# DLRM tower: table ids spread by matmul through idle PSUM, the last picked table split into two column halves, and the tile schedule and warm-up matmuls reordered

A Trainium2 kernel in raw Bass, reviewed for correctness before it was run.

## The reference

~~~python
import numpy as np
import jax
import jax.numpy as jnp
def _softmax(x, axis=-1):
    return jax.nn.softmax(x, axis=axis)
def _gelu(x):
    return jax.nn.gelu(x, approximate=True)
def _silu(x):
    return jax.nn.silu(x)
def _sigmoid(x):
    return jax.nn.sigmoid(x)
def _layernorm(x, axis=-1, eps=1e-05):
    m = jnp.mean(x, axis=axis, keepdims=True)
    v = jnp.var(x, axis=axis, keepdims=True)
    return (x - m) / jnp.sqrt(v + eps)
def _scatter_add(tgt, idx, src, axis=0):
    return tgt.at[idx].add(src)
def _segment_sum(src, seg, n):
    return jax.ops.segment_sum(src, seg, n)
kernel_name = 'mk_dlrm_tower_d1_rec_r8_c52220'
def setup_inputs(seed: int=0):
    np.random.seed(seed)
    _w = jnp.asarray
    def _rec_inputs():
        import jax
        import jax.numpy as jnp
        _tk = jax.random.key(seed)
        ids = jnp.stack([jax.random.randint(jax.random.fold_in(_tk, 200 + f), (512,), 0, v, jnp.int32) for f, v in enumerate([1000, 1000, 1250, 125000, 12500, 12500, 1000, 1000, 12500, 12500, 12500, 12500, 12500, 1250, 12500, 1250, 12500, 1250, 1000, 1000, 1000, 1000, 1000, 1000, 1000, 1000])], axis=1)
        tbl_0 = 0.05 * jax.random.normal(jax.random.fold_in(_tk, 500 + 0), (1000, 128), jnp.float32)
        tbl_1 = 0.05 * jax.random.normal(jax.random.fold_in(_tk, 500 + 1), (1000, 128), jnp.float32)
        tbl_2 = 0.05 * jax.random.normal(jax.random.fold_in(_tk, 500 + 2), (1250, 128), jnp.float32)
        tbl_3 = 0.05 * jax.random.normal(jax.random.fold_in(_tk, 500 + 3), (125000, 128), jnp.float32)
        tbl_4 = 0.05 * jax.random.normal(jax.random.fold_in(_tk, 500 + 4), (12500, 128), jnp.float32)
        tbl_5 = 0.05 * jax.random.normal(jax.random.fold_in(_tk, 500 + 5), (12500, 128), jnp.float32)
        tbl_6 = 0.05 * jax.random.normal(jax.random.fold_in(_tk, 500 + 6), (1000, 128), jnp.float32)
        tbl_7 = 0.05 * jax.random.normal(jax.random.fold_in(_tk, 500 + 7), (1000, 128), jnp.float32)
        tbl_8 = 0.05 * jax.random.normal(jax.random.fold_in(_tk, 500 + 8), (12500, 128), jnp.float32)
        tbl_9 = 0.05 * jax.random.normal(jax.random.fold_in(_tk, 500 + 9), (12500, 128), jnp.float32)
        tbl_10 = 0.05 * jax.random.normal(jax.random.fold_in(_tk, 500 + 10), (12500, 128), jnp.float32)
        tbl_11 = 0.05 * jax.random.normal(jax.random.fold_in(_tk, 500 + 11), (12500, 128), jnp.float32)
        tbl_12 = 0.05 * jax.random.normal(jax.random.fold_in(_tk, 500 + 12), (12500, 128), jnp.float32)
        tbl_13 = 0.05 * jax.random.normal(jax.random.fold_in(_tk, 500 + 13), (1250, 128), jnp.float32)
        tbl_14 = 0.05 * jax.random.normal(jax.random.fold_in(_tk, 500 + 14), (12500, 128), jnp.float32)
        tbl_15 = 0.05 * jax.random.normal(jax.random.fold_in(_tk, 500 + 15), (1250, 128), jnp.float32)
        tbl_16 = 0.05 * jax.random.normal(jax.random.fold_in(_tk, 500 + 16), (12500, 128), jnp.float32)
        tbl_17 = 0.05 * jax.random.normal(jax.random.fold_in(_tk, 500 + 17), (1250, 128), jnp.float32)
        tbl_18 = 0.05 * jax.random.normal(jax.random.fold_in(_tk, 500 + 18), (1000, 128), jnp.float32)
        tbl_19 = 0.05 * jax.random.normal(jax.random.fold_in(_tk, 500 + 19), (1000, 128), jnp.float32)
        tbl_20 = 0.05 * jax.random.normal(jax.random.fold_in(_tk, 500 + 20), (1000, 128), jnp.float32)
        tbl_21 = 0.05 * jax.random.normal(jax.random.fold_in(_tk, 500 + 21), (1000, 128), jnp.float32)
        tbl_22 = 0.05 * jax.random.normal(jax.random.fold_in(_tk, 500 + 22), (1000, 128), jnp.float32)
        tbl_23 = 0.05 * jax.random.normal(jax.random.fold_in(_tk, 500 + 23), (1000, 128), jnp.float32)
        tbl_24 = 0.05 * jax.random.normal(jax.random.fold_in(_tk, 500 + 24), (1000, 128), jnp.float32)
        tbl_25 = 0.05 * jax.random.normal(jax.random.fold_in(_tk, 500 + 25), (1000, 128), jnp.float32)
        _rk = jax.random.fold_in(_tk, 7)
        r_dense_proj = -0.000520686 + 1.00062 * jax.random.normal(jax.random.fold_in(_rk, 101), (512, 128), jnp.float32)
        W_top1 = 0.0405887 * jax.random.normal(jax.random.fold_in(_tk, 801), (607, 512), jnp.float32)
        W_top2 = 0.0441942 * jax.random.normal(jax.random.fold_in(_tk, 802), (512, 256), jnp.float32)
        W_top3 = 0.0625 * jax.random.normal(jax.random.fold_in(_tk, 803), (256, 1), jnp.float32)
        b_top1 = jnp.zeros((512,), jnp.float32)
        b_top2 = jnp.zeros((256,), jnp.float32)
        return (r_dense_proj, ids, tbl_0, tbl_1, tbl_2, tbl_3, tbl_4, tbl_5, tbl_6, tbl_7, tbl_8, tbl_9, tbl_10, tbl_11, tbl_12, tbl_13, tbl_14, tbl_15, tbl_16, tbl_17, tbl_18, tbl_19, tbl_20, tbl_21, tbl_22, tbl_23, tbl_24, tbl_25, W_top1, b_top1, W_top2, b_top2, W_top3)
    r_dense_proj, ids, tbl_0, tbl_1, tbl_2, tbl_3, tbl_4, tbl_5, tbl_6, tbl_7, tbl_8, tbl_9, tbl_10, tbl_11, tbl_12, tbl_13, tbl_14, tbl_15, tbl_16, tbl_17, tbl_18, tbl_19, tbl_20, tbl_21, tbl_22, tbl_23, tbl_24, tbl_25, W_top1, b_top1, W_top2, b_top2, W_top3 = _rec_inputs()
    def _L0_rec_setup():
        import jax, jax.numpy as jnp
        import numpy as np
        key = jax.random.key(seed)
        k1, k2 = jax.random.split(key)
        B, N_SPARSE, D = (2048, 26, 128)
        dense_proj = jax.random.normal(k1, (B, D), dtype=jnp.float32)
        sparse_embs = jax.random.normal(k2, (B, N_SPARSE, D), dtype=jnp.float32)
        return {'dense_proj': dense_proj, 'sparse_embs': sparse_embs}
    _L0_rec_all = _L0_rec_setup()
    _L0_rec_in = {k: v for k, v in _L0_rec_all.items() if k in ()}
    del _L0_rec_all
    return {'r_dense_proj': r_dense_proj, 'ids': ids, 'tbl_0': tbl_0, 'tbl_1': tbl_1, 'tbl_2': tbl_2, 'tbl_3': tbl_3, 'tbl_4': tbl_4, 'tbl_5': tbl_5, 'tbl_6': tbl_6, 'tbl_7': tbl_7, 'tbl_8': tbl_8, 'tbl_9': tbl_9, 'tbl_10': tbl_10, 'tbl_11': tbl_11, 'tbl_12': tbl_12, 'tbl_13': tbl_13, 'tbl_14': tbl_14, 'tbl_15': tbl_15, 'tbl_16': tbl_16, 'tbl_17': tbl_17, 'tbl_18': tbl_18, 'tbl_19': tbl_19, 'tbl_20': tbl_20, 'tbl_21': tbl_21, 'tbl_22': tbl_22, 'tbl_23': tbl_23, 'tbl_24': tbl_24, 'tbl_25': tbl_25, 'W_top1': W_top1, 'b_top1': b_top1, 'W_top2': W_top2, 'b_top2': b_top2, 'W_top3': W_top3}
def reference(r_dense_proj, ids, tbl_0, tbl_1, tbl_2, tbl_3, tbl_4, tbl_5, tbl_6, tbl_7, tbl_8, tbl_9, tbl_10, tbl_11, tbl_12, tbl_13, tbl_14, tbl_15, tbl_16, tbl_17, tbl_18, tbl_19, tbl_20, tbl_21, tbl_22, tbl_23, tbl_24, tbl_25, W_top1, b_top1, W_top2, b_top2, W_top3):
    import jax
    import jax.numpy as jnp
    def _L0_rec_ref(dense_proj, sparse_embs):
        import jax, jax.numpy as jnp
        import numpy as np
        all_vecs = jnp.concatenate([dense_proj[:, None, :], sparse_embs], axis=1)
        n = all_vecs.shape[1]
        interactions = jnp.einsum('bnd,bmd->bnm', all_vecs, all_vecs)
        rows, cols = np.triu_indices(n, k=1)
        interact_flat = interactions[:, rows, cols]
        return jnp.concatenate([dense_proj, interact_flat], axis=1)
    e = jnp.stack([tbl_0[ids[:, 0]], tbl_1[ids[:, 1]], tbl_2[ids[:, 2]], tbl_3[ids[:, 3]], tbl_4[ids[:, 4]], tbl_5[ids[:, 5]], tbl_6[ids[:, 6]], tbl_7[ids[:, 7]], tbl_8[ids[:, 8]], tbl_9[ids[:, 9]], tbl_10[ids[:, 10]], tbl_11[ids[:, 11]], tbl_12[ids[:, 12]], tbl_13[ids[:, 13]], tbl_14[ids[:, 14]], tbl_15[ids[:, 15]], tbl_16[ids[:, 16]], tbl_17[ids[:, 17]], tbl_18[ids[:, 18]], tbl_19[ids[:, 19]], tbl_20[ids[:, 20]], tbl_21[ids[:, 21]], tbl_22[ids[:, 22]], tbl_23[ids[:, 23]], tbl_24[ids[:, 24]], tbl_25[ids[:, 25]]], axis=1)
    z = _L0_rec_ref(r_dense_proj, e)
    z = z.reshape(z.shape[0], -1)
    h = jnp.concatenate([z, r_dense_proj], axis=1)
    h = jnp.maximum(h @ W_top1 + b_top1, 0.0)
    h = jnp.maximum(h @ W_top2 + b_top2, 0.0)
    y = h @ W_top3
    return y
_drawn_inputs = setup_inputs
def setup_inputs(seed=0):
    import zlib
    import numpy as np
    out = dict(_drawn_inputs(seed))
    spreads = {'b_top1': (0.0, 0.1), 'b_top2': (0.0, 0.1)}
    factors = {}
    for name, (base, spread) in spreads.items():
        noise = np.random.default_rng([zlib.crc32(name.encode()), seed]).standard_normal(out[name].shape)
        drawn = base * np.exp(spread * noise) if base else spread * noise
        out[name] = jnp.asarray(drawn.astype(out[name].dtype))
    for name, factor in factors.items():
        out[name] = (out[name] * factor).astype(out[name].dtype)
    return out
~~~

## The kernel before

This version gave wrong values:

~~~text
output 0 (512, 1): relative error 8.394e-02 (under 2e-2 is asked for); farthest at (157, 0): 0.09348902106285095 for 0.2772548794746399
~~~

~~~python
import concourse.bass as bass
from concourse import mybir
from contextlib import ExitStack
BATCH = 512
DIM = 128
TABLES = 26
VECS = TABLES + 1
TILE = 128
TILES = BATCH // TILE
HALF = TILE // 2
Y_TILES = [(0, 2), (2, 3), (3, 4)]
HID1 = 512
HID2 = 256
S1 = HID1 // 128
S2 = HID2 // 128
QUADS = 4
PER_QUAD = HALF // QUADS
CHUNKS = 4
LAYERS = [[(27, 23), (10, 7)],
          [(27, 0), (14, 11)],
          [(27, 4), (19, 15), (4, 0)],
          [(27, 8), (22, 19), (7, 3)]]
PICK_TABLES = [1, 6, 7, 18, 19, 20, 21, 22, 23, 24, 25]
GATHER_TABLES = [f for f in range(TABLES) if f not in PICK_TABLES]
PICKED = len(PICK_TABLES)
GATHERED = len(GATHER_TABLES)
PICK_ROWS = 1000
PER_PART = 8
PICK_PARTS = PICK_ROWS // PER_PART
PIECE = PER_PART // 2
PARTS_A = 112
GROUPS = [(f, min(4, GATHERED - f)) for f in range(0, GATHERED, 4)]
NG = len(GROUPS)
WARM_UPS = 12
TABLE_BUFS = 3
TURNS_AFTER = {1: [(0, 0)], 2: [(0, 1)], 4: [(0, 2)], 5: [(0, 3)], 6: [(1, 0)], 7: [(1, 1)], 9: [(1, 2)], 10: [(1, 3)]}
def turn_by_dve(k):
    return k >= NG * (TILES - 1) and k % 2 == 1
def turns_before(k, by_dve):
    return sum(turn_by_dve(i) == by_dve for i in range(k))
def build_dlrm(nc, a, y_out):
    fp32 = mybir.dt.float32
    fp32r = mybir.dt.float32r
    fp16 = mybir.dt.float16
    bf16 = mybir.dt.bfloat16
    i32 = mybir.dt.int32
    ALU = mybir.AluOpType
    ACT = mybir.ActivationFunctionType
    ctx = ExitStack()
    with ctx:
        def sb(name, shape, dt=fp32):
            return ctx.enter_context(nc.sbuf_tensor(name, shape, dt))
        def bank(name):
            return ctx.enter_context(nc.psum_tensor(name, [128, 512], fp32))
        def two_banks(name):
            return ctx.enter_context(nc.psum_tensor(name, [128, 1024], fp32))
        def sem(name):
            return ctx.enter_context(nc.semaphore(name))
        ids = sb("ids", [128, TILES, GATHERED], i32)
        rows = sb("rows", [128, TILES, GATHERED, DIM])
        vecs = sb("vecs", [128, BATCH, VECS])
        dense = sb("dense", [128, BATCH])
        pairs = sb("pairs", [128, CHUNKS, BATCH])
        w1 = sb("w1", [128, CHUNKS, HID1])
        w1_dense = sb("w1_dense", [128, HID1])
        w1_dense_both = sb("w1_dense_both", [128, 2, HID1])
        w2 = sb("w2", [128, S1, HID2])
        w3 = sb("w3", [128, S2])
        b1 = sb("b1", [128, S1])
        b2 = sb("b2", [128, S2])
        identity = sb("identity", [128, 128])
        h1 = [sb(f"h1_{i}", [128, S1, TILE]) for i in range(2)]
        h2 = sb("h2", [128, S2, BATCH])
        y = sb("y", [1, BATCH])
        minus_first = sb("minus_first", [PICK_PARTS, 1])
        pick_ids = [sb(f"pick_ids{i}", [128, BATCH], i32) for i in range(TABLE_BUFS)]
        offset = [sb(f"offset{i}", [PICK_PARTS, BATCH], fp16) for i in range(2)]
        table = [sb(f"table{i}", [PICK_PARTS, PER_PART, DIM]) for i in range(TABLE_BUFS)]
        table_hi = [sb(f"table_hi{i}", [PICK_PARTS, PER_PART, DIM], fp32r) for i in range(2)]
        table_lo = [sb(f"table_lo{i}", [PICK_PARTS, PER_PART, DIM], fp32r) for i in range(2)]
        act_probe = sb("act_probe", [1, 2])
        blank = sb("blank", [128, 512], bf16)
        onehot = [sb(f"onehot{i}", [PICK_PARTS, PIECE, BATCH], fp32r) for i in range(2)]
        turned = [bank(f"turned{i}") for i in range(2)]
        gram = [two_banks(f"gram{i}") for i in range(2)]
        shared = [bank(f"shared{i}") for i in range(2)]
        y_sum = turned[0][0:1, :]
        ids_in = sem("ids_in")
        minus_first_in = sem("minus_first_in")
        dense_in = sem("dense_in")
        w1_in = sem("w1_in")
        w1_dense_in = sem("w1_dense_in")
        w2_in = sem("w2_in")
        small_in = sem("small_in")
        pick_ids_in = [sem(f"pick_ids_in{i}") for i in range(TABLE_BUFS)]
        table_in = [sem(f"table_in{i}") for i in range(TABLE_BUFS)]
        rows_in = [[sem(f"rows_in{t}_{g}") for g in range(NG)] for t in range(TILES)]
        identity_zero = sem("identity_zero")
        identity_ready = sem("identity_ready")
        pairs_zero = sem("pairs_zero")
        w1_dense_ready = sem("w1_dense_ready")
        dense_placed = sem("dense_placed")
        table_hi_ready = sem("table_hi_ready")
        table_lo_ready = sem("table_lo_ready")
        offset_ready = sem("offset_ready")
        onehot_ready = sem("onehot_ready")
        act_probe_zero = sem("act_probe_zero")
        blank_zero = sem("blank_zero")
        onehot_used = sem("onehot_used")
        picked_placed = sem("picked_placed")
        turned_ready = sem("turned_ready")
        turned_act = sem("turned_act")
        turned_dve = sem("turned_dve")
        gram_ready = sem("gram_ready")
        layer_act = sem("layer_act")
        layer_dve = sem("layer_dve")
        pairs_act = sem("pairs_act")
        pairs_dve = sem("pairs_dve")
        h1_sum_ready = sem("h1_sum_ready")
        h1_ready = sem("h1_ready")
        h2_sum_ready = sem("h2_sum_ready")
        h2_ready = sem("h2_ready")
        y_sum_ready = sem("y_sum_ready")
        y_ready = sem("y_ready")
        y_stored = sem("y_stored")
        block = ctx.enter_context(nc.Block())
        def load_pick_ids(eng, u):
            if u >= TABLE_BUFS:
                eng.wait_ge(offset_ready, u - TABLE_BUFS + 1)
            i = u % TABLE_BUFS
            eng.dma_start(pick_ids[i][:, :], a["pick_ids"][u:u + 1, :].to_broadcast([128, BATCH])
                          ).then_inc(pick_ids_in[i], 16)
        def load_table(eng, u):
            if u >= TABLE_BUFS:
                eng.wait_ge(table_hi_ready, u - TABLE_BUFS + 1)
                eng.wait_ge(table_lo_ready, u - TABLE_BUFS + 1)
            i = u % TABLE_BUFS
            of = a[f"tbl_{PICK_TABLES[u]}"].rearrange("(p r) d -> p r d", r=PER_PART)
            eng.dma_start(table[i][0:PARTS_A, :, :], of[0:PARTS_A]).then_inc(table_in[i], 16)
            eng.dma_start(table[i][PARTS_A:PICK_PARTS, :, :], of[PARTS_A:PICK_PARTS]).then_inc(table_in[i], 16)
        @block.sync
        def _(sp):
            sp.dma_start(ids[:, :, :], a["ids"]).then_inc(ids_in, 16)
            load_table(sp, 0)
            load_pick_ids(sp, 1)
            load_table(sp, 1)
            sp.dma_start(dense[:, :], a["dense_t"]).then_inc(dense_in, 16)
            for u in range(2, PICKED):
                load_pick_ids(sp, u)
                load_table(sp, u)
            sp.dma_start(w1_dense_both[:, :, :], a["w1_dense"]).then_inc(w1_dense_in, 16)
            sp.dma_start(w1[:, :, :], a["w1_pairs"]).then_inc(w1_in, 16)
            sp.dma_start(b1[:, :], a["b1"]).then_inc(small_in, 16)
            sp.dma_start(b2[:, :], a["b2"]).then_inc(small_in, 16)
            sp.dma_start(w3[:, :], a["w3"]).then_inc(small_in, 16)
            sp.dma_start(w2[:, :, :], a["w2"]).then_inc(w2_in, 16)
            sp.wait_ge(y_ready, len(Y_TILES))
            sp.dma_start(y_out, y[:, :]).then_inc(y_stored, 16)
            sp.wait_ge(y_stored, 16)
        @block.gpsimd
        def _(pool):
            nc.gpsimd.memset(identity[:, :], 0.0).then_inc(identity_zero, 1)
            pool.wait_ge(identity_zero, 1)
            nc.gpsimd.affine_select(out=identity[:, :], in_=identity[:, :], compare_op=ALU.not_equal,
                                    fill=1.0, base=0, pattern=[[-1, 128]],
                                    channel_multiplier=1).then_inc(identity_ready, 1)
            pool.wait_ge(ids_in, 16)
            for t in range(TILES):
                for g, (f0, n) in enumerate(GROUPS):
                    for f in range(f0, f0 + n):
                        pool.indirect_dma_start(
                            rows[:, t, f, :], None, a[f"tbl_{GATHER_TABLES[f]}"],
                            bass.IndirectOffsetOnAxis(ids[:, t, f:f + 1], 0)).then_inc(rows_in[t][g], 16)
        @block.tensor
        def _(pe):
            def keep_warm(count, free_bank):
                for _ in range(count):
                    nc.tensor.matmul(free_bank[:, 0:512], blank[:, 0:128], blank[:, :], start=True, stop=True)
            def pick(u):
                if u >= 2:
                    pe.wait_ge(picked_placed, u - 1)
                for c0, part in [(0, 0), (0, 1), (PIECE, 0), (PIECE, 1)]:
                    if c0 == 0:
                        pe.wait_ge((table_hi_ready, table_lo_ready)[part], u + 1)
                    for c in range(c0, c0 + PIECE):
                        if part == 0:
                            pe.wait_ge(onehot_ready, PER_PART * u + c + 1)
                        last = nc.tensor.matmul(shared[u % 2][:, :], (table_hi, table_lo)[part][u % 2][:, c, :],
                                                onehot[c0 // PIECE][:, c - c0, :],
                                                start=c == 0 and part == 0, stop=c == PER_PART - 1 and part == 1)
                    if part == 1:
                        last.then_inc(onehot_used, 1)
            def turn(t, g):
                k = t * NG + g
                f0, n = GROUPS[g]
                pe.wait_ge(rows_in[t][g], 16 * n)
                if k >= 2:
                    by_dve = turn_by_dve(k - 2)
                    pe.wait_ge(turned_dve if by_dve else turned_act, turns_before(k - 1, by_dve))
                for u in range(n):
                    last = nc.tensor.transpose(turned[k % 2][:, u * 128:(u + 1) * 128],
                                               rows[:, t, f0 + u, :], identity[:, :])
                last.then_inc(turned_ready, 1)
            def products(t, half):
                if half == 0:
                    pe.wait_ge(turned_act, turns_before(NG * (t + 1), False))
                    if t == TILES - 1:
                        pe.wait_ge(turned_dve, turns_before(NG * TILES, True))
                    if t == 0:
                        pe.wait_ge(dense_placed, 1)
                        pe.wait_ge(picked_placed, PICKED)
                    if t >= 2:
                        pe.wait_ge(pairs_act, t - 1)
                        pe.wait_ge(pairs_dve, t - 1)
                for i in range(PER_QUAD):
                    for j in range(QUADS):
                        x = vecs[:, t * TILE + half * HALF + PER_QUAD * j + i, :]
                        o0 = half * 512 + i * VECS
                        last = nc.tensor.matmul(gram[t % 2][32 * j:32 * j + VECS, o0:o0 + VECS],
                                                x, x, start=True, stop=True)
                if half == 1:
                    last.then_inc(gram_ready, 1)
            def layer1(t, slices=range(S1)):
                cols = slice(t * TILE, (t + 1) * TILE)
                if t == 0:
                    pe.wait_ge(dense_in, 16)
                    pe.wait_ge(w1_in, 16)
                    pe.wait_ge(w1_dense_ready, 1)
                for s in slices:
                    if s < 2 and t >= 1:
                        pe.wait_ge(h2_ready, S2 * (t - 1) + s + 1)
                    elif s >= 2:
                        pe.wait_ge(h1_ready, S1 * t + s - 1)
                    o = slice(s * 128, (s + 1) * 128)
                    out = shared[s % 2][:, 0:TILE]
                    nc.tensor.matmul(out, w1_dense[:, o], dense[:, cols], start=True, stop=False)
                    if s == 0:
                        pe.wait_ge(pairs_act, t + 1)
                        pe.wait_ge(pairs_dve, t + 1)
                    for c in range(CHUNKS):
                        last = nc.tensor.matmul(out, w1[:, c, o], pairs[:, c, cols],
                                                start=False, stop=c == CHUNKS - 1)
                    last.then_inc(h1_sum_ready, 1)
            def layer2(t):
                if t == 0:
                    pe.wait_ge(w2_in, 16)
                pe.wait_ge(h1_ready, S1 * (t + 1))
                for o in range(S2):
                    for s in range(S1):
                        last = nc.tensor.matmul(shared[o][:, 0:TILE], w2[:, s, o * 128:(o + 1) * 128],
                                                h1[t % 2][:, s, :], start=s == 0, stop=s == S1 - 1)
                    last.then_inc(h2_sum_ready, 1)
            def layer3(k):
                t0, t1 = Y_TILES[k]
                if k == 0:
                    pe.wait_ge(small_in, 48)
                    pe.wait_ge(turned_act, turns_before(NG * TILES, False))
                else:
                    pe.wait_ge(y_ready, k)
                cols = slice(t0 * TILE, t1 * TILE)
                for o in range(S2):
                    pe.wait_ge(h2_ready, S2 * (t1 - 1) + o + 1)
                    last = nc.tensor.matmul(y_sum[:, cols], w3[:, o:o + 1], h2[:, o, cols],
                                            start=o == 0, stop=o == S2 - 1)
                last.then_inc(y_sum_ready, 1)
            pe.wait_ge(blank_zero, 1)
            keep_warm(WARM_UPS, gram[1])
            for u in range(PICKED):
                pick(u)
                if u == 0:
                    pe.wait_ge(identity_ready, 1)
                for t, g in TURNS_AFTER.get(u, []):
                    turn(t, g)
            products(0, 0)
            turn(2, 0)
            products(0, 1)
            keep_warm(2, gram[1])
            products(1, 0)
            turn(2, 1)
            keep_warm(2, gram[1])
            products(1, 1)
            layer1(0, [0, 1])
            turn(2, 2)
            layer1(0, [2, 3])
            turn(2, 3)
            layer2(0)
            products(2, 0)
            layer1(1, [0, 1])
            products(2, 1)
            layer1(1, [2, 3])
            turn(3, 0)
            turn(3, 1)
            layer2(1)
            layer1(2, [0, 1])
            turn(3, 2)
            layer1(2, [2, 3])
            turn(3, 3)
            products(3, 0)
            layer2(2)
            products(3, 1)
            layer3(0)
            keep_warm(2, gram[0])
            layer1(3)
            layer3(1)
            layer2(3)
            layer3(2)
        def put_pairs(copy, t, js, layer, q):
            rows_n, first = LAYERS[q][layer]
            for j in js:
                src = gram[t % 2][32 * j:32 * j + rows_n, :].rearrange("n (h x) -> n h x", h=2)
                src = src[:, :, 0:PER_QUAD * VECS].rearrange("n h (i m) -> n m h i", m=VECS)
                to = pairs[32 * q:32 * q + rows_n, :, t * TILE:(t + 1) * TILE]
                to = to.rearrange("n c (h j i) -> n c h j i", h=2, j=QUADS)
                last = copy(to[:, :, :, j, :], src[:, first:first + CHUNKS, :, :])
            return last
        @block.scalar
        def _(act):
            def place_turned(t, g):
                k = t * NG + g
                f0, n = GROUPS[g]
                act.wait_ge(turned_ready, k + 1)
                nc.scalar.copy(vecs[:, t * TILE:(t + 1) * TILE, 1 + f0:1 + f0 + n].rearrange("d b n -> d n b"),
                               turned[k % 2][:, 0:n * 128].rearrange("d (n b) -> d n b", n=n)
                               ).then_inc(turned_act, 1)
            def find_offset(u):
                act.wait_ge(pick_ids_in[u % TABLE_BUFS], 16 * (u // TABLE_BUFS + 1))
                if u >= 2:
                    act.wait_ge(onehot_ready, PER_PART * (u - 1))
                nc.scalar.activation(offset[u % 2][:, :], pick_ids[u % TABLE_BUFS][0:PICK_PARTS, :], ACT.Identity,
                                     bias=minus_first[:, 0:1]).then_inc(offset_ready, 1)
            def split_table(u):
                act.wait_ge(table_in[u % TABLE_BUFS], 32 * (u // TABLE_BUFS + 1))
                if u >= 2:
                    act.wait_ge(onehot_used, 2 * (u - 1))
                nc.scalar.copy(table_hi[u % 2][:, :, :], table[u % TABLE_BUFS][:, :, :]).then_inc(table_hi_ready, 1)
            def place_picked(u):
                act.wait_ge(onehot_used, 2 * (u + 1))
                nc.scalar.copy(vecs[:, :, 1 + GATHERED + u], shared[u % 2][:, :]).then_inc(picked_placed, 1)
            def pairs_first(t):
                act.wait_ge(gram_ready, t + 1)
                for q in range(QUADS):
                    last = put_pairs(nc.scalar.copy, t, (0, 2), 0, q)
                last.then_inc(layer_act, 1)
            def pairs_second(t):
                act.wait_ge(layer_act, 2 * t + 1)
                put_pairs(nc.scalar.copy, t, (0, 2), 1, 2)
                put_pairs(nc.scalar.copy, t, (0, 2), 1, 3).then_inc(layer_act, 1)
                put_pairs(nc.scalar.copy, t, (0, 2), 1, 0)
                put_pairs(nc.scalar.copy, t, (0, 2), 1, 1)
            def pairs_third(t):
                act.wait_ge(layer_act, 2 * t + 2)
                put_pairs(nc.scalar.copy, t, (0, 2), 2, 2)
                put_pairs(nc.scalar.copy, t, (0, 2), 2, 3).then_inc(pairs_act, 1)
            def relu1(t, slices=range(S1)):
                if t >= 2:
                    act.wait_ge(h2_sum_ready, S2 * (t - 1))
                for s in slices:
                    act.wait_ge(h1_sum_ready, S1 * t + s + 1)
                    nc.scalar.activation(h1[t % 2][:, s, :], shared[s % 2][:, 0:TILE],
                                         ACT.Relu, bias=b1[:, s:s + 1]).then_inc(h1_ready, 1)
            load_pick_ids(act, 0)
            act.dma_start(minus_first[:, :], a["minus_first"]).then_inc(minus_first_in, 16)
            act.wait_ge(act_probe_zero, 1)
            nc.scalar.activation(act_probe[:, 1:2], act_probe[:, 0:1], ACT.Relu)
            split_table(0)
            act.wait_ge(minus_first_in, 16)
            act.wait_ge(offset_ready, 1)
            find_offset(1)
            split_table(1)
            find_offset(2)
            act.wait_ge(dense_in, 16)
            nc.scalar.copy(vecs[:, :, 0], dense[:, :]).then_inc(dense_placed, 1)
            for u in range(PICKED):
                if u + 2 < PICKED:
                    split_table(u + 2)
                place_picked(u)
                if u + 3 < PICKED:
                    find_offset(u + 3)
                for t, g in TURNS_AFTER.get(u, []):
                    place_turned(t, g)
            place_turned(2, 0)
            act.wait_ge(pairs_zero, 1)
            pairs_first(0)
            pairs_second(0)
            pairs_third(0)
            place_turned(2, 1)
            pairs_first(1)
            act.wait_ge(small_in, 48)
            relu1(0, [0, 1])
            place_turned(2, 2)
            pairs_second(1)
            relu1(0, [2, 3])
            place_turned(2, 3)
            pairs_third(1)
            relu1(1, [0, 1])
            pairs_first(2)
            relu1(1, [2, 3])
            pairs_second(2)
            place_turned(3, 0)
            pairs_third(2)
            relu1(2, [0, 1])
            place_turned(3, 2)
            relu1(2, [2, 3])
            pairs_first(3)
            pairs_second(3)
            pairs_third(3)
            relu1(3)
        @block.vector
        def _(dve):
            def relu2(t):
                for o in range(S2):
                    dve.wait_ge(h2_sum_ready, S2 * t + o + 1)
                    nc.vector.tensor_scalar(h2[:, o, t * TILE:(t + 1) * TILE], shared[o][:, 0:TILE],
                                            b2[:, o:o + 1], 0.0, ALU.add, ALU.max).then_inc(h2_ready, 1)
            def place_y(k):
                dve.wait_ge(y_sum_ready, k + 1)
                cols = slice(Y_TILES[k][0] * TILE, Y_TILES[k][1] * TILE)
                nc.vector.tensor_copy(y[:, cols], y_sum[:, cols]).then_inc(y_ready, 1)
            def place_turned(t, g):
                k = t * NG + g
                f0, n = GROUPS[g]
                dve.wait_ge(turned_ready, k + 1)
                nc.vector.tensor_copy(vecs[:, t * TILE:(t + 1) * TILE, 1 + f0:1 + f0 + n].rearrange("d b n -> d n b"),
                                      turned[k % 2][:, 0:n * 128].rearrange("d (n b) -> d n b", n=n)
                                      ).then_inc(turned_dve, 1)
            def place_pairs(t):
                dve.wait_ge(gram_ready, t + 1)
                for q in range(QUADS):
                    last = put_pairs(nc.vector.tensor_copy, t, (1, 3), 0, q)
                last.then_inc(layer_dve, 1)
                dve.wait_ge(layer_dve, 2 * t + 1)
                put_pairs(nc.vector.tensor_copy, t, (1, 3), 1, 2)
                put_pairs(nc.vector.tensor_copy, t, (1, 3), 1, 3).then_inc(layer_dve, 1)
                put_pairs(nc.vector.tensor_copy, t, (1, 3), 1, 0)
                put_pairs(nc.vector.tensor_copy, t, (1, 3), 1, 1)
                dve.wait_ge(layer_dve, 2 * t + 2)
                put_pairs(nc.vector.tensor_copy, t, (1, 3), 2, 2)
                put_pairs(nc.vector.tensor_copy, t, (1, 3), 2, 3).then_inc(pairs_dve, 1)
            def make_low(u):
                dve.wait_ge(table_hi_ready, u + 1)
                if u >= 2:
                    dve.wait_ge(onehot_used, 2 * (u - 1))
                nc.vector.tensor_tensor(table_lo[u % 2][:, :, :], table[u % TABLE_BUFS][:, :, :],
                                        table_hi[u % 2][:, :, :].bitcast(fp32), ALU.subtract
                                        ).then_inc(table_lo_ready, 1)
            def compare(u, half):
                if u >= 1:
                    dve.wait_ge(onehot_used, 2 * (u - 1) + half + 1)
                for k in range(PIECE):
                    nc.vector.tensor_scalar(onehot[half][:, k, :], offset[u % 2][:, :], float(half * PIECE + k),
                                            None, ALU.is_equal).then_inc(onehot_ready, 1)
            nc.vector.memset(blank[:, :], 0.0).then_inc(blank_zero, 1)
            nc.vector.memset(act_probe[:, :], 0.0).then_inc(act_probe_zero, 1)
            nc.vector.memset(pairs[:, :, :], 0.0).then_inc(pairs_zero, 1)
            dve.wait_ge(pick_ids_in[0], 16)
            dve.wait_ge(minus_first_in, 16)
            nc.vector.tensor_scalar(offset[0][:, :], pick_ids[0][0:PICK_PARTS, :], minus_first[:, 0:1], None,
                                    ALU.add).then_inc(offset_ready, 1)
            dve.wait_ge(offset_ready, 1)
            compare(0, 0)
            make_low(0)
            compare(0, 1)
            for u in range(1, PICKED):
                make_low(u)
                dve.wait_ge(offset_ready, u + 1)
                compare(u, 0)
                compare(u, 1)
            dve.wait_ge(w1_dense_in, 16)
            nc.vector.tensor_tensor(w1_dense[:, :], w1_dense_both[:, 0, :], w1_dense_both[:, 1, :],
                                    ALU.add).then_inc(w1_dense_ready, 1)
            dve.wait_ge(pairs_zero, 1)
            place_pairs(0)
            place_pairs(1)
            dve.wait_ge(small_in, 48)
            relu2(0)
            place_pairs(2)
            place_turned(3, 1)
            relu2(1)
            place_turned(3, 3)
            place_pairs(3)
            relu2(2)
            place_y(0)
            place_y(1)
            relu2(3)
            place_y(2)
def kernel(**inputs):
    import numpy as _np
    import concourse.bacc as _bacc
    from concourse import mybir as _mybir
    from concourse.bass_utils import run_bass_kernel_spmd as _run
    x = {k: _np.asarray(v) for k, v in inputs.items()}
    W1 = x["W_top1"]
    number = [0] + [1 + f for f in GATHER_TABLES + PICK_TABLES]
    row_of = {}
    for n in range(VECS):
        for m in range(n + 1, VECS):
            row_of[n, m] = DIM + len(row_of)
    n_pairs = len(row_of)
    w1_pairs = _np.zeros((128, CHUNKS, HID1), W1.dtype)
    for q in range(QUADS):
        for c in range(CHUNKS):
            for n in range(VECS):
                m = [first for rows_n, first in LAYERS[q] if n < rows_n][-1] + c
                k = row_of.pop(tuple(sorted((number[n], number[m]))), None)
                if k is not None:
                    w1_pairs[32 * q + n, c] = W1[k]
    assert not row_of
    ids = x["ids"]
    arrays = {
        "ids": ids[:, GATHER_TABLES].reshape(TILES, 128, GATHERED).transpose(1, 0, 2),
        "pick_ids": ids[:, PICK_TABLES].T,
        "minus_first": -PER_PART * _np.arange(PICK_PARTS, dtype=_np.float32)[:, None],
        "dense_t": x["r_dense_proj"].T,
        "w1_dense": _np.stack([W1[:DIM], W1[DIM + n_pairs:]], axis=1),
        "w1_pairs": w1_pairs,
        "w2": x["W_top2"].reshape(S1, 128, HID2).transpose(1, 0, 2),
        "w3": x["W_top3"].reshape(S2, 128).T,
        "b1": x["b_top1"].reshape(S1, 128).T,
        "b2": x["b_top2"].reshape(S2, 128).T,
    }
    for f in range(TABLES):
        arrays[f"tbl_{f}"] = x[f"tbl_{f}"]
    nc = _bacc.Bacc("TRN2", target_bir_lowering=False, num_devices=1)
    arrays = {k: _np.ascontiguousarray(v) for k, v in arrays.items()}
    aps = {k: nc.dram_tensor(f"in_{k}", v.shape, _mybir.dt.from_np(v.dtype), kind="ExternalInput").ap()
           for k, v in arrays.items()}
    y_out = nc.dram_tensor("out_y", (BATCH, 1), _mybir.dt.float32, kind="ExternalOutput").ap()
    build_dlrm(nc, aps, y_out.rearrange("b o -> o b"))
    r = _run(nc, [{f"in_{k}": v for k, v in arrays.items()}], core_ids=[0])
    return r.results[0]["out_y"]
~~~

## The change

The change replaces eleven broadcast DMAs of picked ids by one small load. A one-hot `chooser` matmul spreads each id row over 125 partitions into the `gram[0]` banks, which are idle at that stage. The last picked table is done in two column halves, so the products of tiles 0 and 1 can start before tiles 2 and 3 have their last embedding. Turns, products, layers and warm-up matmuls are reordered to keep TensorE busy, and the warm-ups between the products of tile 1 move from `gram[1]` to a transpose bank.

~~~diff
--- before.py
+++ after.py
@@ -32,9 +32,10 @@
 GROUPS = [(f, min(4, GATHERED - f)) for f in range(0, GATHERED, 4)]
 NG = len(GROUPS)
 WARM_UPS = 12
 TABLE_BUFS = 3
-TURNS_AFTER = {1: [(0, 0)], 2: [(0, 1)], 4: [(0, 2)], 5: [(0, 3)], 6: [(1, 0)], 7: [(1, 1)], 9: [(1, 2)], 10: [(1, 3)]}
+LAST = PICKED - 1
+TURNS_AFTER = {1: [(0, 0)], 2: [(0, 1)], 4: [(0, 2)], 5: [(0, 3)], 6: [(1, 0)], 7: [(1, 1)], 9: [(1, 2)]}
 def turn_by_dve(k):
     return k >= NG * (TILES - 1) and k % 2 == 1
 def turns_before(k, by_dve):
     return sum(turn_by_dve(i) == by_dve for i in range(k))
@@ -72,9 +73,11 @@
         h1 = [sb(f"h1_{i}", [128, S1, TILE]) for i in range(2)]
         h2 = sb("h2", [128, S2, BATCH])
         y = sb("y", [1, BATCH])
         minus_first = sb("minus_first", [PICK_PARTS, 1])
-        pick_ids = [sb(f"pick_ids{i}", [128, BATCH], i32) for i in range(TABLE_BUFS)]
+        pick_ids = sb("pick_ids", [PICKED, BATCH], i32)
+        pick_ids_half = sb("pick_ids_half", [PICKED, BATCH], fp16)
+        chooser = sb("chooser", [PICKED, PICKED, PICK_PARTS], fp16)
         offset = [sb(f"offset{i}", [PICK_PARTS, BATCH], fp16) for i in range(2)]
         table = [sb(f"table{i}", [PICK_PARTS, PER_PART, DIM]) for i in range(TABLE_BUFS)]
         table_hi = [sb(f"table_hi{i}", [PICK_PARTS, PER_PART, DIM], fp32r) for i in range(2)]
         table_lo = [sb(f"table_lo{i}", [PICK_PARTS, PER_PART, DIM], fp32r) for i in range(2)]
@@ -91,9 +94,14 @@
         w1_in = sem("w1_in")
         w1_dense_in = sem("w1_dense_in")
         w2_in = sem("w2_in")
         small_in = sem("small_in")
-        pick_ids_in = [sem(f"pick_ids_in{i}") for i in range(TABLE_BUFS)]
+        pick_ids_in = sem("pick_ids_in")
+        pick_ids_half_ready = sem("pick_ids_half_ready")
+        chooser_zero = sem("chooser_zero")
+        chooser_ready = sem("chooser_ready")
+        spread_ready = sem("spread_ready")
+        picked_ready = sem("picked_ready")
         table_in = [sem(f"table_in{i}") for i in range(TABLE_BUFS)]
         rows_in = [[sem(f"rows_in{t}_{g}") for g in range(NG)] for t in range(TILES)]
         identity_zero = sem("identity_zero")
         identity_ready = sem("identity_ready")
@@ -123,14 +131,8 @@
         y_sum_ready = sem("y_sum_ready")
         y_ready = sem("y_ready")
         y_stored = sem("y_stored")
         block = ctx.enter_context(nc.Block())
-        def load_pick_ids(eng, u):
-            if u >= TABLE_BUFS:
-                eng.wait_ge(offset_ready, u - TABLE_BUFS + 1)
-            i = u % TABLE_BUFS
-            eng.dma_start(pick_ids[i][:, :], a["pick_ids"][u:u + 1, :].to_broadcast([128, BATCH])
-                          ).then_inc(pick_ids_in[i], 16)
         def load_table(eng, u):
             if u >= TABLE_BUFS:
                 eng.wait_ge(table_hi_ready, u - TABLE_BUFS + 1)
                 eng.wait_ge(table_lo_ready, u - TABLE_BUFS + 1)
@@ -141,13 +143,11 @@
         @block.sync
         def _(sp):
             sp.dma_start(ids[:, :, :], a["ids"]).then_inc(ids_in, 16)
             load_table(sp, 0)
-            load_pick_ids(sp, 1)
             load_table(sp, 1)
             sp.dma_start(dense[:, :], a["dense_t"]).then_inc(dense_in, 16)
             for u in range(2, PICKED):
-                load_pick_ids(sp, u)
                 load_table(sp, u)
             sp.dma_start(w1_dense_both[:, :, :], a["w1_dense"]).then_inc(w1_dense_in, 16)
             sp.dma_start(w1[:, :, :], a["w1_pairs"]).then_inc(w1_in, 16)
             sp.dma_start(b1[:, :], a["b1"]).then_inc(small_in, 16)
@@ -163,8 +163,13 @@
             pool.wait_ge(identity_zero, 1)
             nc.gpsimd.affine_select(out=identity[:, :], in_=identity[:, :], compare_op=ALU.not_equal,
                                     fill=1.0, base=0, pattern=[[-1, 128]],
                                     channel_multiplier=1).then_inc(identity_ready, 1)
+            nc.gpsimd.memset(chooser[:, :, :], 0.0).then_inc(chooser_zero, 1)
+            pool.wait_ge(chooser_zero, 1)
+            nc.gpsimd.affine_select(out=chooser[:, :, :], in_=chooser[:, :, :], compare_op=ALU.not_equal,
+                                    fill=1.0, base=0, pattern=[[-1, PICKED], [0, PICK_PARTS]],
+                                    channel_multiplier=1).then_inc(chooser_ready, 1)
             pool.wait_ge(ids_in, 16)
             for t in range(TILES):
                 for g, (f0, n) in enumerate(GROUPS):
                     for f in range(f0, f0 + n):
@@ -175,22 +180,26 @@
         def _(pe):
             def keep_warm(count, free_bank):
                 for _ in range(count):
                     nc.tensor.matmul(free_bank[:, 0:512], blank[:, 0:128], blank[:, :], start=True, stop=True)
-            def pick(u):
+            def spread(u):
                 if u >= 2:
-                    pe.wait_ge(picked_placed, u - 1)
-                for c0, part in [(0, 0), (0, 1), (PIECE, 0), (PIECE, 1)]:
-                    if c0 == 0:
-                        pe.wait_ge((table_hi_ready, table_lo_ready)[part], u + 1)
-                    for c in range(c0, c0 + PIECE):
+                    pe.wait_ge(offset_ready, u - 1)
+                nc.tensor.matmul(gram[0][0:PICK_PARTS, u % 2 * 512:u % 2 * 512 + BATCH], chooser[:, u, :],
+                                 pick_ids_half[:, :], start=True, stop=True).then_inc(spread_ready, 1)
+            def pick(u, half, cols=slice(0, BATCH), bank_no=None):
+                out = shared[u % 2 if bank_no is None else bank_no][:, cols]
+                for part, ready in enumerate((table_hi_ready, table_lo_ready)):
+                    if half == 0:
+                        pe.wait_ge(ready, u + 1)
+                    for c in range(half * PIECE, half * PIECE + PIECE):
                         if part == 0:
                             pe.wait_ge(onehot_ready, PER_PART * u + c + 1)
-                        last = nc.tensor.matmul(shared[u % 2][:, :], (table_hi, table_lo)[part][u % 2][:, c, :],
-                                                onehot[c0 // PIECE][:, c - c0, :],
-                                                start=c == 0 and part == 0, stop=c == PER_PART - 1 and part == 1)
-                    if part == 1:
-                        last.then_inc(onehot_used, 1)
+                        last = nc.tensor.matmul(out, (table_hi, table_lo)[part][u % 2][:, c, :],
+                                                onehot[half][:, c - half * PIECE, cols],
+                                                start=half == 0 and part == 0 and c == 0,
+                                                stop=half == 1 and part == 1 and c == PER_PART - 1)
+                return last
             def turn(t, g):
                 k = t * NG + g
                 f0, n = GROUPS[g]
                 pe.wait_ge(rows_in[t][g], 16 * n)
@@ -209,8 +218,9 @@
                     if t == 0:
                         pe.wait_ge(dense_placed, 1)
                         pe.wait_ge(picked_placed, PICKED)
                     if t >= 2:
+                        pe.wait_ge(picked_placed, PICKED + 1)
                         pe.wait_ge(pairs_act, t - 1)
                         pe.wait_ge(pairs_dve, t - 1)
                 for i in range(PER_QUAD):
                     for j in range(QUADS):
@@ -264,43 +274,59 @@
                                             start=o == 0, stop=o == S2 - 1)
                 last.then_inc(y_sum_ready, 1)
             pe.wait_ge(blank_zero, 1)
             keep_warm(WARM_UPS, gram[1])
-            for u in range(PICKED):
-                pick(u)
+            pe.wait_ge(chooser_ready, 1)
+            pe.wait_ge(pick_ids_half_ready, 1)
+            spread(0)
+            spread(1)
+            for u in range(PICKED - 1):
+                if u >= 2:
+                    pe.wait_ge(picked_placed, u - 1)
+                pick(u, 0).then_inc(onehot_used, 1)
+                pick(u, 1).then_inc(onehot_used, 1)
+                if u + 2 < PICKED:
+                    spread(u + 2)
                 if u == 0:
                     pe.wait_ge(identity_ready, 1)
                 for t, g in TURNS_AFTER.get(u, []):
                     turn(t, g)
+            first, second = slice(0, BATCH // 2), slice(BATCH // 2, BATCH)
+            pe.wait_ge(picked_placed, PICKED - 2)
+            pick(LAST, 0, first)
+            pick(LAST, 1, first).then_inc(picked_ready, 1)
+            turn(1, 3)
             products(0, 0)
+            pe.wait_ge(picked_placed, PICKED - 1)
+            pick(LAST, 0, second, (LAST + 1) % 2)
+            products(0, 1)
+            pick(LAST, 1, second, (LAST + 1) % 2).then_inc(picked_ready, 1)
             turn(2, 0)
-            products(0, 1)
-            keep_warm(2, gram[1])
             products(1, 0)
             turn(2, 1)
-            keep_warm(2, gram[1])
+            keep_warm(6, turned[0])
             products(1, 1)
             layer1(0, [0, 1])
             turn(2, 2)
             layer1(0, [2, 3])
             turn(2, 3)
+            products(2, 0)
             layer2(0)
-            products(2, 0)
+            products(2, 1)
             layer1(1, [0, 1])
-            products(2, 1)
+            turn(3, 0)
             layer1(1, [2, 3])
-            turn(3, 0)
             turn(3, 1)
             layer2(1)
             layer1(2, [0, 1])
             turn(3, 2)
-            layer1(2, [2, 3])
             turn(3, 3)
             products(3, 0)
+            layer1(2, [2, 3])
+            products(3, 1)
             layer2(2)
-            products(3, 1)
             layer3(0)
-            keep_warm(2, gram[0])
+            keep_warm(4, gram[0])
             layer1(3)
             layer3(1)
             layer2(3)
             layer3(2)
@@ -318,25 +344,30 @@
             def place_turned(t, g):
                 k = t * NG + g
                 f0, n = GROUPS[g]
                 act.wait_ge(turned_ready, k + 1)
-                nc.scalar.copy(vecs[:, t * TILE:(t + 1) * TILE, 1 + f0:1 + f0 + n].rearrange("d b n -> d n b"),
-                               turned[k % 2][:, 0:n * 128].rearrange("d (n b) -> d n b", n=n)
+                nc.scalar.copy(vecs[:, t * TILE:(t + 1) * TILE, 1 + f0:1 + f0 + n],
+                               turned[k % 2][:, 0:n * 128].rearrange("d (n b) -> d b n", n=n)
                                ).then_inc(turned_act, 1)
             def find_offset(u):
-                act.wait_ge(pick_ids_in[u % TABLE_BUFS], 16 * (u // TABLE_BUFS + 1))
+                act.wait_ge(spread_ready, u + 1)
                 if u >= 2:
                     act.wait_ge(onehot_ready, PER_PART * (u - 1))
-                nc.scalar.activation(offset[u % 2][:, :], pick_ids[u % TABLE_BUFS][0:PICK_PARTS, :], ACT.Identity,
-                                     bias=minus_first[:, 0:1]).then_inc(offset_ready, 1)
+                nc.scalar.activation(offset[u % 2][:, :], gram[0][0:PICK_PARTS, u % 2 * 512:u % 2 * 512 + BATCH],
+                                     ACT.Identity, bias=minus_first[:, 0:1]).then_inc(offset_ready, 1)
             def split_table(u):
                 act.wait_ge(table_in[u % TABLE_BUFS], 32 * (u // TABLE_BUFS + 1))
                 if u >= 2:
                     act.wait_ge(onehot_used, 2 * (u - 1))
                 nc.scalar.copy(table_hi[u % 2][:, :, :], table[u % TABLE_BUFS][:, :, :]).then_inc(table_hi_ready, 1)
             def place_picked(u):
                 act.wait_ge(onehot_used, 2 * (u + 1))
                 nc.scalar.copy(vecs[:, :, 1 + GATHERED + u], shared[u % 2][:, :]).then_inc(picked_placed, 1)
+            def place_last(half):
+                act.wait_ge(picked_ready, half + 1)
+                cols = slice(half * BATCH // 2, (half + 1) * BATCH // 2)
+                nc.scalar.copy(vecs[:, cols, 1 + GATHERED + LAST], shared[(LAST + half) % 2][:, cols]
+                               ).then_inc(picked_placed, 1)
             def pairs_first(t):
                 act.wait_ge(gram_ready, t + 1)
                 for q in range(QUADS):
                     last = put_pairs(nc.scalar.copy, t, (0, 2), 0, q)
@@ -357,47 +388,48 @@
                 for s in slices:
                     act.wait_ge(h1_sum_ready, S1 * t + s + 1)
                     nc.scalar.activation(h1[t % 2][:, s, :], shared[s % 2][:, 0:TILE],
                                          ACT.Relu, bias=b1[:, s:s + 1]).then_inc(h1_ready, 1)
-            load_pick_ids(act, 0)
+            act.dma_start(pick_ids[:, :], a["pick_ids"]).then_inc(pick_ids_in, 16)
             act.dma_start(minus_first[:, :], a["minus_first"]).then_inc(minus_first_in, 16)
             act.wait_ge(act_probe_zero, 1)
             nc.scalar.activation(act_probe[:, 1:2], act_probe[:, 0:1], ACT.Relu)
+            act.wait_ge(minus_first_in, 16)
+            find_offset(0)
             split_table(0)
-            act.wait_ge(minus_first_in, 16)
-            act.wait_ge(offset_ready, 1)
             find_offset(1)
             split_table(1)
-            find_offset(2)
             act.wait_ge(dense_in, 16)
             nc.scalar.copy(vecs[:, :, 0], dense[:, :]).then_inc(dense_placed, 1)
-            for u in range(PICKED):
+            for u in range(PICKED - 1):
                 if u + 2 < PICKED:
+                    find_offset(u + 2)
                     split_table(u + 2)
                 place_picked(u)
-                if u + 3 < PICKED:
-                    find_offset(u + 3)
                 for t, g in TURNS_AFTER.get(u, []):
                     place_turned(t, g)
-            place_turned(2, 0)
+            place_last(0)
+            place_turned(1, 3)
             act.wait_ge(pairs_zero, 1)
             pairs_first(0)
             pairs_second(0)
             pairs_third(0)
+            place_last(1)
+            place_turned(2, 0)
             place_turned(2, 1)
+            act.wait_ge(small_in, 48)
             pairs_first(1)
-            act.wait_ge(small_in, 48)
             relu1(0, [0, 1])
             place_turned(2, 2)
             pairs_second(1)
             relu1(0, [2, 3])
             place_turned(2, 3)
             pairs_third(1)
             relu1(1, [0, 1])
             pairs_first(2)
+            place_turned(3, 0)
             relu1(1, [2, 3])
             pairs_second(2)
-            place_turned(3, 0)
             pairs_third(2)
             relu1(2, [0, 1])
             place_turned(3, 2)
             relu1(2, [2, 3])
@@ -419,10 +451,10 @@
             def place_turned(t, g):
                 k = t * NG + g
                 f0, n = GROUPS[g]
                 dve.wait_ge(turned_ready, k + 1)
-                nc.vector.tensor_copy(vecs[:, t * TILE:(t + 1) * TILE, 1 + f0:1 + f0 + n].rearrange("d b n -> d n b"),
-                                      turned[k % 2][:, 0:n * 128].rearrange("d (n b) -> d n b", n=n)
+                nc.vector.tensor_copy(vecs[:, t * TILE:(t + 1) * TILE, 1 + f0:1 + f0 + n],
+                                      turned[k % 2][:, 0:n * 128].rearrange("d (n b) -> d b n", n=n)
                                       ).then_inc(turned_dve, 1)
             def place_pairs(t):
                 dve.wait_ge(gram_ready, t + 1)
                 for q in range(QUADS):
@@ -451,12 +483,10 @@
                                             None, ALU.is_equal).then_inc(onehot_ready, 1)
             nc.vector.memset(blank[:, :], 0.0).then_inc(blank_zero, 1)
             nc.vector.memset(act_probe[:, :], 0.0).then_inc(act_probe_zero, 1)
             nc.vector.memset(pairs[:, :, :], 0.0).then_inc(pairs_zero, 1)
-            dve.wait_ge(pick_ids_in[0], 16)
-            dve.wait_ge(minus_first_in, 16)
-            nc.vector.tensor_scalar(offset[0][:, :], pick_ids[0][0:PICK_PARTS, :], minus_first[:, 0:1], None,
-                                    ALU.add).then_inc(offset_ready, 1)
+            dve.wait_ge(pick_ids_in, 16)
+            nc.vector.tensor_copy(pick_ids_half[:, :], pick_ids[:, :]).then_inc(pick_ids_half_ready, 1)
             dve.wait_ge(offset_ready, 1)
             compare(0, 0)
             make_low(0)
             compare(0, 1)
~~~

## The check

The check is the build for the chip, then a run in the instruction-level simulator with its race detector on. The run must end, and the outputs must be finite and agree with the reference within bounds. The ways it can end:

A. it passes
B. a data race: two accesses to the same memory (SBUF, PSUM or DRAM) that nothing orders, a PSUM bank conflict among them
C. a semaphore race: a wait that different increments can meet, or an increment or clear that is not ordered with a wait and can change what the wait sees
D. deadlock or hang: instructions wait on each other for ever, whether the build finds the cycle, the simulator stops, or the run times out
E. NaN or inf turns up in an output or on the way
F. wrong values: finite, but they differ from the reference by more than the check allows
G. a read of memory that was never written or still holds another tile's data, or an access out of bounds
H. the build refuses the kernel: no space, an operand or instruction that the hardware rules do not allow, or a check of the builder such as low-precision accumulation
I. the chip stops the program with an error

## The review, before the run

**The old fault.** The old order ran `products(1, 0)`, then `keep_warm(2, gram[1])`, then `products(1, 1)`. The warm-up wrote zeros over `gram[1][:, 0:512]`, which held tile 1, half 0 (batch rows 128 to 191). The reported row 157 lies there. The new code writes to `turned[0]` instead, so this cause is gone.

**Least trusted: `keep_warm(6, turned[0])`.**
- PE runs `turn(2, 0)`, `products(1, 0)`, `turn(2, 1)`, `keep_warm(6, turned[0])`.
- NG is 4, so `turn(2, 0)` is k=8 and leaves its transposes in `turned[0]`. ScalarE reads them in `place_turned(2, 0)`, which raises `turned_act` to 9.
- `products(1, 0)` waits `turns_before(8, False)` = 8. It takes neither the `t == 0` nor the `t >= 2` waits.
- `turn(2, 1)` is k=9 and waits for k=7, which is also `turned_act >= 8`.
- The first PE wait for 9 is in `turn(2, 2)`, after the warm-ups. `keep_warm` itself has no wait.
- No other semaphore covers it. The last `picked_placed` wait before this point is for 10, and `pairs_act` is waited for only later, in `layer1(0)`.
- ScalarE reaches that read only after about twenty `put_pairs` copies for tile 0 and `place_last(1)`, while PE has 64 small products and one turn. The two may well meet in time.
- Full-bank writes from PE and a ScalarE read of the same bytes are therefore unordered. If the write lands first, tile 2 gets zeros for tables of group 0.

**Second doubt: `shared[1]`.** `place_last(1)` reads `shared[1][:, 256:512]` after `pairs_third(0)`. `layer1(0)` with s=1 writes `shared[1][:, 0:128]` after `pairs_act >= 1`, which is raised before `place_last(1)`. The wait `picked_placed >= PICKED + 1` comes only in `products(2, 0)`. The columns differ but the bank and partitions are the same. The Trainium skill's PSUM page says a TensorE write and a ScalarE read in one bank and quadrant collide even at disjoint columns.

**Checked and found ordered.**
- `spread(u)` reuses its `gram[0]` bank after `offset_ready >= u - 1`, which means offset u-2 has been read.
- `products(0, 0)` overwrites the spread banks only after `onehot_ready` 88. The compares behind it waited `offset_ready` 11.
- `offset[u % 2]` is rewritten after `onehot_ready >= 8(u-1)`.
- One-hot buffers: `compare(10, 1)` needs `onehot_used` 20, and ten full picks give exactly 20. Nobody waits for more.
- `picked_placed` counts 10 + 1 + 1. `products(0, 0)` needs 11 and tiles 2 and 3 need 12.
- Last pick: the first half goes to `shared[0]` after table 8 is placed, and the second to `shared[1]` after table 9. Each group has one start in its own bank, and the products between its halves go to `gram[0]`.
- The late `keep_warm(4, gram[0])` follows `layer1(2)`, which waited `pairs_act` and `pairs_dve` 3.
- `y_sum` in `turned[0]` waits `turned_act` 14, which covers k=14.

**Deadlock.** ScalarE's `find_offset(u + 2)` needs `spread(u + 2)`, which PE issues after `pick(u)`. That pick needs tables and offsets already made, the one-hots that VectorE makes from those offsets, and for u >= 2 `place_picked(u - 2)`, which ScalarE issues earlier. The tail order of turns, relus and products also closes: `products(3, 0)` needs `place_turned(3, 2)` and `(3, 3)`, neither of which needs `layer1(2, [2, 3])`.

**Shapes and numerics.** `chooser` is 11 by 11 by 125, with ones where p equals u. Ids below 1000 and offsets down to -992 are exact in fp16. Each spread output is 512 fp32 columns, one bank. `place_turned` now permutes the source instead of the destination, with the same element mapping. SBUF use falls, and no operand looks illegal.

Chances: A 5%, B 85%, C 1%, D 2%, E 1%, F 4%, G 1%, H 1%, I 0%.
Forecast: B

## The result

The version failed with a data race.

~~~text
PsumBankConflict: PSUM bank conflict (core 0): PE WRITE(turned0) and the earlier Activation READ(turned0) both use PSUM bank 0, partitions 0-31, and nothing orders them: the earlier instruction is Activation instruction #67 and engine PE is only synchronized with Activation instructions through #45. Two engines may not access one 2048-byte PSUM bank within the same 32-partition quadrant at the same time, reads included and whether or not their bytes overlap (here partitions 0-127 on Activation and 0-127 on PE): the bank is one single-ported RAM per partition and the hardware does not arbitrate. On trn2 the NEFF runs to completion and NRT reports TRAINIUM_NC_ERROR_TYPE_PSUM_COLLISION (NRT_EXEC_COMPLETED_WITH_ERR, code 1004), a colliding read can return corrupted data and a colliding Activation or DVE write is mostly dropped; measured for every pairing of a PE write, an Activation read or write and a DVE read or write in one block, clean across quadrants and across banks. Order the two with a semaphore wait, or put them on different banks. (neuron-cc's scheduler fences such pairs, in a pass concourse does not run; Tile serializes the accesses to each PSUM bank.)
Prior Instruction I-1576 : ACT TensorCopy wait:S[turned_ready]>=9 out=[dt.float32@vecs_set+6913:[[13824, 128], [27, 128], [1, 4]]] in=[dt.float32@turned0_set:[[512, 128], [1, 128], [128, 4]]]  update:S[turned_act]++1
Current Instruction I-906 :  PE Matmult out=[dt.float32@turned0_set:[[512, 128], [1, 512]]] in=[dt.bfloat16@blank_set:[[512, 128], [1, 512]], dt.bfloat16@blank_set:[[512, 128], [1, 128]]] start_tensor_calc=True stop_tensor_calc=True tile_size=(128, 128) tile_position=(0, 0) 
~~~

## The repair

A later version passed the same check. Against the failing version:

~~~diff
--- before.py
+++ after.py
@@ -236,6 +236,7 @@
                     pe.wait_ge(dense_in, 16)
                     pe.wait_ge(w1_in, 16)
                     pe.wait_ge(w1_dense_ready, 1)
+                    pe.wait_ge(picked_placed, PICKED + 1)
                 for s in slices:
                     if s < 2 and t >= 1:
                         pe.wait_ge(h2_ready, S2 * (t - 1) + s + 1)
@@ -303,7 +304,7 @@
             turn(2, 0)
             products(1, 0)
             turn(2, 1)
-            keep_warm(6, turned[0])
+            keep_warm(6, shared[LAST % 2])
             products(1, 1)
             layer1(0, [0, 1])
             turn(2, 2)
~~~

## Which parts matter

Each of these was run through the same check:

- only the part of the repair at lines 239 to 239 (from `for s in slices:`) of the failing version: failed with a data race, as before
- only the part of the repair at lines 306 to 306 (from `keep_warm(6, turned[0])`) of the failing version: failed with a data race ("PsumBankConflict: PSUM bank conflict (core 0): PE WRITE(shared1) and the earlier Activation READ(shared1) both use PSUM bank 7, partitions 0-31, and nothing orders them: the earlier instruction is Activation instruction #66 and engine PE is only synchronized with Activation instructions through #65. Two engines may not access one 2048-byte PSUM bank within the same 32-partition quadrant at the same time, reads included and whether or not their bytes overlap (here partitions 0-127 on Activation and 0-127 on PE): the bank is one single-ported RAM per parti")

## Why

**The first conflict.** It is between `keep_warm(6, turned[0])` on PE and the read in `place_turned(2, 0)` on ScalarE.

- PE runs `turn(2, 0)`, `products(1, 0)`, `turn(2, 1)`, `keep_warm(6, turned[0])`. With NG = 4, `turn(2, 0)` is k = 8 and puts its transposes in `turned[0]`.
- ScalarE reads that bank in `place_turned(2, 0)`. The message's prior instruction is this copy. It waits for `turned_ready` 9, and its output offset 6913 is 256 × 27 + 1, tile 2, group 0. It would raise `turned_act` to 9.
- `products(1, 0)` waits for `turned_act` 8, and `turn(2, 1)`, k = 9, also waits only for 8. `keep_warm` has no wait. The first PE wait for 9 is in `turn(2, 2)`, after the warm-ups.

The numbers in the message fit the code. Counting ScalarE's two DMA starts and its compute instructions in order, #45 is `place_turned(1, 3)`, the increment to 8. The three pair functions for tile 0 then make 8 + 8 + 4 = 20 copies, #46 to #65. `place_last(1)` is #66 and `place_turned(2, 0)` is #67. PE is known to be past #45, and the read is #67.

**The second conflict.** `place_last(1)` reads `shared[1][:, 256:512]` as #66. In `layer1(0, [0, 1])`, slice 1 writes `shared[1][:, 0:128]`. Before that PE has waited for `pairs_act` 1, which is raised by #65, one instruction too early. The first PE wait for `picked_placed` 12 is in `products(2, 0)`, after that write. The columns are disjoint, but the bank is the same.

**The repair.** Both parts are needed, and the runs decide this.

- With only the warm-up line changed, the check reports `shared1`, with #66 unordered and PE synchronized through #65.
- With only the wait added, the check still fails with a data race as before. The warm-ups come earlier in PE's stream than that wait.

`keep_warm(6, shared[LAST % 2])` moves the warm-ups to `shared[0]`, since LAST is 10. ScalarE's last read of that bank before them is `place_last(0)`, which raises `picked_placed` to 11. `products(0, 0)` has already waited for PICKED = 11. The next user is slice 0 of `layer1(0)`, a PE write that starts a new sum, so the warm-up zeros are never read.

`pe.wait_ge(picked_placed, PICKED + 1)` in the `t == 0` block of `layer1` puts #66 before any layer-1 write. The same wait in `products(2, 0)` then holds nothing back. Each edit removes one unordered pair; neither hides it from the check.

The chooser matmul, the fp16 ids, the split last table and the permuted source in `place_turned` are unchanged in the version that passes. They have nothing to do with the fault, except that the split created the late read in `place_last(1)`.

**Not settled.** Whether the accesses overlap in time is not shown, nor what values the failing version would have given. Keeping `turned[0]` and waiting for `turned_act` 9 before the warm-ups should also order the first pair, at the price of holding PE until ScalarE finishes tile 0's pairs and the two copies after them; not run.

## On a chip

Yes, where the two accesses meet in time: the Trainium skill's PSUM page says a TensorE write and a ScalarE read in one bank and quadrant raise a collision error and mostly return wrong data to the reader, even at disjoint columns. By the code, a warm-up that lands before the `turned[0]` read would also leave zeros in tile 2's first four gathered vectors. No chip run is shown, so how often this would happen is open.

## The review in hindsight

The forecast and the place were right. The deciding step was to number the turn, "`turn(2, 0)` is k=8", and compare the increment its reader makes, 9, with the highest `turned_act` value PE had waited for, 8. The review then closed the other routes: `keep_warm` has no wait of its own, and `picked_placed` and `pairs_act` do not cover the read. Its "about twenty `put_pairs` copies" matches the gap from #45 to #66.

It also named the second conflict, on `shared[1]`, with the right reason: `pairs_act` is raised before `place_last(1)`. The run with only the warm-up line repaired reports exactly that pair. The review lists it as a second doubt; the lines it quotes already settle it.

## What to carry to other kernels

A dummy matmul that keeps the engine busy is a real PSUM write, here of a full bank. When it moves to another bank, find that bank's last earlier access on each other engine, read or write, check that the writer is ordered after it (here, by a wait for at least the semaphore value it raises), and check that the bank holds nothing still to be read. When a piece of work on another engine is moved later in its stream, check each wait that used to cover it: a wait on the increment just before it covers nothing after. Disjoint columns do not separate two engines inside one PSUM bank, and fixing the first reported pair does not show that it was the only one.
